# Expert-choice FFN: issuing the last expert's output-row move from the combine stage, with the move made a shared helper

A Trainium2 kernel in raw Bass, reviewed for correctness before it was run.

## The reference

~~~python
import numpy as np
import jax
import jax.numpy as jnp
def _softmax(x, axis=-1):
    return jax.nn.softmax(x, axis=axis)
def _gelu(x):
    return jax.nn.gelu(x, approximate=True)
def _silu(x):
    return jax.nn.silu(x)
def _sigmoid(x):
    return jax.nn.sigmoid(x)
def _layernorm(x, axis=-1, eps=1e-05):
    m = jnp.mean(x, axis=axis, keepdims=True)
    v = jnp.var(x, axis=axis, keepdims=True)
    return (x - m) / jnp.sqrt(v + eps)
def _scatter_add(tgt, idx, src, axis=0):
    return tgt.at[idx].add(src)
def _segment_sum(src, seg, n):
    return jax.ops.segment_sum(src, seg, n)
kernel_name = 'mk_hybrid_d1_jaxref_r8_50ffb7'
def setup_inputs(seed: int=0):
    np.random.seed(seed)
    _w = jnp.asarray
    def _L0_attn_a_setup():
        import jax, jax.numpy as jnp
        import numpy as np
        import math
        NUM_BUCKETS = 32
        MAX_DISTANCE = 128
        HEADS = 16
        D_MODEL = 128
        def _relative_position_bucket(rel_pos, num_buckets=NUM_BUCKETS, max_distance=MAX_DISTANCE):
            n = jnp.maximum(-rel_pos, 0)
            max_exact = num_buckets // 2
            is_small = n < max_exact
            val_large = max_exact + (jnp.log(jnp.maximum(n, 1).astype(jnp.float32) / max_exact) / math.log(max_distance / max_exact) * (num_buckets - max_exact)).astype(jnp.int32)
            val_large = jnp.minimum(val_large, num_buckets - 1)
            return jnp.where(is_small, n, val_large)
        key = jax.random.key(seed)
        ks = jax.random.split(key, 7)
        d = D_MODEL
        s = 1.0 / math.sqrt(d)
        x = jax.random.normal(ks[0], (2, 256, d), dtype=jnp.float32)
        Wq = jax.random.normal(ks[1], (d, d), dtype=jnp.float32) * s
        Wk = jax.random.normal(ks[2], (d, d), dtype=jnp.float32) * s
        Wv = jax.random.normal(ks[3], (d, d), dtype=jnp.float32) * s
        Wo = jax.random.normal(ks[4], (d, d), dtype=jnp.float32) * s
        bo = jnp.zeros((d,), dtype=jnp.float32)
        rel_emb = jax.random.normal(ks[5], (NUM_BUCKETS, HEADS), dtype=jnp.float32) * 0.02
        return {'x': x, 'Wq': Wq, 'Wk': Wk, 'Wv': Wv, 'Wo': Wo, 'bo': bo, 'rel_emb': rel_emb}
    _L0_attn_a_in = _L0_attn_a_setup()
    def _L0_attn_b_setup():
        import jax, jax.numpy as jnp
        import numpy as np
        HEADS = 16
        DIM_HEAD = 64
        ROT_DIM = 32
        SCALE = DIM_HEAD ** (-0.5)
        def _rope(x):
            n = x.shape[2]
            inv_freq = 1.0 / 10000.0 ** (jnp.arange(0, ROT_DIM, 2, dtype=jnp.float32) / ROT_DIM)
            ang = jnp.arange(n, dtype=jnp.float32)[:, None] * inv_freq[None, :]
            cos, sin = (jnp.cos(ang), jnp.sin(ang))
            x_rot, x_pass = (x[..., :ROT_DIM], x[..., ROT_DIM:])
            x1 = x_rot[..., 0::2]
            x2 = x_rot[..., 1::2]
            y1 = x1 * cos - x2 * sin
            y2 = x2 * cos + x1 * sin
            y = jnp.stack([y1, y2], axis=-1).reshape(x_rot.shape)
            return jnp.concatenate([y, x_pass], axis=-1)
        key = jax.random.key(seed)
        ks = jax.random.split(key, 5)
        b, n, d = (4, 256, 128)
        inner = HEADS * DIM_HEAD
        return {'queries': jax.random.normal(ks[0], (b, n, d), jnp.float32), 'Wq': jax.random.normal(ks[1], (d, inner), jnp.float32) * d ** (-0.5), 'Wkv': jax.random.normal(ks[2], (d, 2 * inner), jnp.float32) * d ** (-0.5), 'Wout': jax.random.normal(ks[3], (inner, d), jnp.float32) * inner ** (-0.5), 'bout': jnp.zeros((d,), jnp.float32)}
    _L0_attn_b_in = _L0_attn_b_setup()
    def _L0_ffn_setup():
        import jax, jax.numpy as jnp
        import numpy as np
        B, S, D = (4, 512, 128)
        E, F_EXP = (16, 256)
        F_C = 2.0
        F_SH = 256
        key = jax.random.key(seed)
        ks = jax.random.split(key, 8)
        s = 0.02
        return {'hidden_states': jax.random.normal(ks[0], (B, S, D), jnp.float32), 'gate_w': jax.random.normal(ks[1], (E, D), jnp.float32) * s, 'Wg': jax.random.normal(ks[2], (E, F_EXP, D), jnp.float32) * s, 'Wu': jax.random.normal(ks[3], (E, F_EXP, D), jnp.float32) * s, 'Wd': jax.random.normal(ks[4], (E, D, F_EXP), jnp.float32) * s, 'Ws_g': jax.random.normal(ks[5], (F_SH, D), jnp.float32) * s, 'Ws_u': jax.random.normal(ks[6], (F_SH, D), jnp.float32) * s, 'Ws_d': jax.random.normal(ks[7], (D, F_SH), jnp.float32) * s}
    _L0_ffn_in = _L0_ffn_setup()
    _d = {'L0_attn_a_x': _L0_attn_a_in['x'], 'L0_attn_a_Wq': _L0_attn_a_in['Wq'], 'L0_attn_a_Wk': _L0_attn_a_in['Wk'], 'L0_attn_a_Wv': _L0_attn_a_in['Wv'], 'L0_attn_a_Wo': _L0_attn_a_in['Wo'], 'L0_attn_a_bo': _L0_attn_a_in['bo'], 'L0_attn_a_rel_emb': _L0_attn_a_in['rel_emb'], 'L0_attn_b_Wq': _L0_attn_b_in['Wq'], 'L0_attn_b_Wkv': _L0_attn_b_in['Wkv'], 'L0_attn_b_Wout': _L0_attn_b_in['Wout'], 'L0_attn_b_bout': _L0_attn_b_in['bout'], 'L0_ffn_gate_w': _L0_ffn_in['gate_w'], 'L0_ffn_Wg': _L0_ffn_in['Wg'], 'L0_ffn_Wu': _L0_ffn_in['Wu'], 'L0_ffn_Wd': _L0_ffn_in['Wd'], 'L0_ffn_Ws_g': _L0_ffn_in['Ws_g'], 'L0_ffn_Ws_u': _L0_ffn_in['Ws_u'], 'L0_ffn_Ws_d': _L0_ffn_in['Ws_d']}
    _x0 = _d['L0_attn_a_x']
    _d['L0_attn_a_x'] = jax.random.normal(jax.random.fold_in(jax.random.key(seed), 1), (16, 256, 128), dtype=_x0.dtype)
    del _x0
    return _d
def reference(L0_attn_a_x, L0_attn_a_Wq, L0_attn_a_Wk, L0_attn_a_Wv, L0_attn_a_Wo, L0_attn_a_bo, L0_attn_a_rel_emb, L0_attn_b_Wq, L0_attn_b_Wkv, L0_attn_b_Wout, L0_attn_b_bout, L0_ffn_gate_w, L0_ffn_Wg, L0_ffn_Wu, L0_ffn_Wd, L0_ffn_Ws_g, L0_ffn_Ws_u, L0_ffn_Ws_d):
    def _L0_attn_a_ref(x, Wq, Wk, Wv, Wo, bo, rel_emb):
        import jax, jax.numpy as jnp
        import numpy as np
        import math
        NUM_BUCKETS = 32
        MAX_DISTANCE = 128
        HEADS = 16
        D_MODEL = 128
        def _relative_position_bucket(rel_pos, num_buckets=NUM_BUCKETS, max_distance=MAX_DISTANCE):
            n = jnp.maximum(-rel_pos, 0)
            max_exact = num_buckets // 2
            is_small = n < max_exact
            val_large = max_exact + (jnp.log(jnp.maximum(n, 1).astype(jnp.float32) / max_exact) / math.log(max_distance / max_exact) * (num_buckets - max_exact)).astype(jnp.int32)
            val_large = jnp.minimum(val_large, num_buckets - 1)
            return jnp.where(is_small, n, val_large)
        b, n, d = x.shape
        h = HEADS
        dh = d // h
        scale = dh ** (-0.5)
        q = (x @ Wq).reshape(b, n, h, dh).transpose(0, 2, 1, 3)
        k = (x @ Wk).reshape(b, n, h, dh).transpose(0, 2, 1, 3)
        v = (x @ Wv).reshape(b, n, h, dh).transpose(0, 2, 1, 3)
        sim = jnp.einsum('bhid,bhjd->bhij', q, k) * scale
        pos = jnp.arange(n, dtype=jnp.int32)
        rel_pos = pos[None, :] - pos[:, None]
        buckets = _relative_position_bucket(rel_pos)
        bias = rel_emb[buckets]
        sim = sim + jnp.transpose(bias, (2, 0, 1))[None]
        mask_value = -jnp.finfo(sim.dtype).max
        causal_mask = jnp.triu(jnp.ones((n, n), dtype=bool), k=1)
        sim = jnp.where(causal_mask[None, None], mask_value, sim)
        attn = jax.nn.softmax(sim, axis=-1)
        out = jnp.einsum('bhij,bhjd->bhid', attn, v)
        out = out.transpose(0, 2, 1, 3).reshape(b, n, d)
        return out @ Wo + bo
    def _L0_attn_b_ref(queries, Wq, Wkv, Wout, bout):
        import jax, jax.numpy as jnp
        import numpy as np
        HEADS = 16
        DIM_HEAD = 64
        ROT_DIM = 32
        SCALE = DIM_HEAD ** (-0.5)
        def _rope(x):
            n = x.shape[2]
            inv_freq = 1.0 / 10000.0 ** (jnp.arange(0, ROT_DIM, 2, dtype=jnp.float32) / ROT_DIM)
            ang = jnp.arange(n, dtype=jnp.float32)[:, None] * inv_freq[None, :]
            cos, sin = (jnp.cos(ang), jnp.sin(ang))
            x_rot, x_pass = (x[..., :ROT_DIM], x[..., ROT_DIM:])
            x1 = x_rot[..., 0::2]
            x2 = x_rot[..., 1::2]
            y1 = x1 * cos - x2 * sin
            y2 = x2 * cos + x1 * sin
            y = jnp.stack([y1, y2], axis=-1).reshape(x_rot.shape)
            return jnp.concatenate([y, x_pass], axis=-1)
        b, n, _ = queries.shape
        q = queries @ Wq
        kv = queries @ Wkv
        k, v = jnp.split(kv, 2, axis=-1)
        split_heads = lambda t: t.reshape(b, n, HEADS, DIM_HEAD).transpose(0, 2, 1, 3)
        q, k, v = (split_heads(q), split_heads(k), split_heads(v))
        q, k = (_rope(q), _rope(k))
        sim = jnp.einsum('bhid,bhjd->bhij', q, k) * SCALE
        attn = jax.nn.softmax(sim, axis=-1)
        out = jnp.einsum('bhij,bhjd->bhid', attn, v)
        out = out.transpose(0, 2, 1, 3).reshape(b, n, HEADS * DIM_HEAD)
        return out @ Wout + bout
    def _L0_ffn_ref(hidden_states, gate_w, Wg, Wu, Wd, Ws_g, Ws_u, Ws_d):
        import jax, jax.numpy as jnp
        import numpy as np
        B, S, D = (4, 512, 128)
        E, F_EXP = (16, 256)
        F_C = 2.0
        F_SH = 256
        b, s, d = hidden_states.shape
        e = gate_w.shape[0]
        cap = int(s * F_C / e)
        logits = jnp.einsum('bsd,ed->bse', hidden_states, gate_w)
        scores = jax.nn.softmax(logits, axis=-1).transpose(0, 2, 1)
        topk_w, topk_idx = jax.lax.top_k(scores, cap)
        x_tok = jnp.take_along_axis(hidden_states[:, None, :, :], topk_idx[..., None], axis=2)
        g = jnp.einsum('becd,efd->becf', x_tok, Wg)
        u = jnp.einsum('becd,efd->becf', x_tok, Wu)
        h = jax.nn.gelu(g, approximate=False) * u
        eo = jnp.einsum('becf,edf->becd', h, Wd) * topk_w[..., None]
        offs = (jnp.arange(b) * s)[:, None, None]
        flat_idx = (topk_idx + offs).reshape(-1)
        flat = jnp.zeros((b * s, d), hidden_states.dtype)
        flat = flat.at[flat_idx].add(eo.reshape(-1, d))
        out = flat.reshape(b, s, d)
        gs = jnp.einsum('bsd,fd->bsf', hidden_states, Ws_g)
        us = jnp.einsum('bsd,fd->bsf', hidden_states, Ws_u)
        shared = jnp.einsum('bsf,df->bsd', jax.nn.gelu(gs, approximate=False) * us, Ws_d)
        return out + shared
    x = L0_attn_a_x
    x = x + _L0_attn_a_ref(_layernorm(x, axis=-1), L0_attn_a_Wq, L0_attn_a_Wk, L0_attn_a_Wv, L0_attn_a_Wo, L0_attn_a_bo, L0_attn_a_rel_emb)
    x = x + _L0_ffn_ref(_layernorm(x, axis=-1), L0_ffn_gate_w, L0_ffn_Wg, L0_ffn_Wu, L0_ffn_Wd, L0_ffn_Ws_g, L0_ffn_Ws_u, L0_ffn_Ws_d)
    x = x + _L0_attn_b_ref(_layernorm(x, axis=-1), L0_attn_b_Wq, L0_attn_b_Wkv, L0_attn_b_Wout, L0_attn_b_bout)
    x = x + _L0_ffn_ref(_layernorm(x, axis=-1), L0_ffn_gate_w, L0_ffn_Wg, L0_ffn_Wu, L0_ffn_Wd, L0_ffn_Ws_g, L0_ffn_Ws_u, L0_ffn_Ws_d)
    return x
_drawn_inputs = setup_inputs
def setup_inputs(seed=0):
    import zlib
    import numpy as np
    out = dict(_drawn_inputs(seed))
    spreads = {'L0_attn_a_bo': (0.0, 0.1), 'L0_attn_b_bout': (0.0, 0.1)}
    factors = {'L0_attn_a_rel_emb': 8.0,
     'L0_ffn_gate_w': 8.0,
     'L0_ffn_Wg': 8.0,
     'L0_ffn_Wu': 8.0,
     'L0_ffn_Wd': 8.0,
     'L0_ffn_Ws_g': 3.611,
     'L0_ffn_Ws_u': 3.548,
     'L0_ffn_Ws_d': 3.559}
    for name, (base, spread) in spreads.items():
        noise = np.random.default_rng([zlib.crc32(name.encode()), seed]).standard_normal(out[name].shape)
        drawn = base * np.exp(spread * noise) if base else spread * noise
        out[name] = jnp.asarray(drawn.astype(out[name].dtype))
    for name, factor in factors.items():
        out[name] = (out[name] * factor).astype(out[name].dtype)
    return out
~~~

## The kernel before

This version passed the check below.

Parts that the change does not touch are left out, as marked.

~~~python
import math
from contextlib import ExitStack, contextmanager
import numpy as np
import concourse.bass as bass
from concourse import mybir
F32 = mybir.dt.float32
F32R = mybir.dt.float32r
BF16 = mybir.dt.bfloat16
ALU = mybir.AluOpType
ACT = mybir.ActivationFunctionType
AX = mybir.AxisListType
NB = 16
N = 256
D = 128
NH = 2
NT = NB * NH
EPS = 1e-5
BIG = 1.0e38
@contextmanager
def semaphores(nc, tag, names):
    held = {n: nc.alloc_semaphore(tag + n) for n in names.split()}
    yield held
# ... lines 23 to 58 left out
def causal_attention(nc, ctx, x, ident, x_in, wq, wk, wv, wo, bo, rel_emb, buckets):
    H, DH = 16, 8
    GROUPS, GH = 4, 4
    SCALE = DH ** -0.5
    LT, LP, LN_ = 3, 6, 8
    PARTS = [(0, 2), (1, 1), (2, 0), (0, 1), (1, 0), (0, 0)]
    RUNS = [(5, 1), (3, 2), (0, 3)]
    place_of = lambda side, p: p if side == 0 else 2 - p
    KR = DH * len(PARTS)
    def sb(name, shape, dt=F32):
        return ctx.enter_context(nc.sbuf_tensor("a_" + name, shape, dt))
    def bank(name):
        return ctx.enter_context(nc.psum_tensor("a_" + name, [128, 512], F32))
# ... lines 72 to 93 left out
    parts = nc.dram_tensor("a_parts", (2, 2, 3, DH, H, N), BF16)
    SKEW = 8
    scratch = nc.dram_tensor("a_bias_by_distance", (SKEW, H, 384), F32)
    S, PT = [bank("S0"), bank("S1")], [bank("PT0"), bank("PT1")]
    OT, ON, QK, M = bank("OT"), bank("ON"), bank("QK"), bank("M")
# ... lines 99 to 103 left out
    N_EV_ACT = 4
    DRAIN = 14
    B_STEP, W_STEP = 10, 12
    X_STEP = 1
    LOOPS = (NB - 2) // 2
# ... lines 109 to 117 left out
    def tile(b, half):
        return bass.ds(2 * b + half, 1)
    def real(b):
        return not (isinstance(b, int) and b < 0)
    blk = ctx.enter_context(nc.Block())
    @blk.sync
    def _(sp):
        for n, w in enumerate((wq, wk, wv, wo)):
# ... lines 126 to 135 left out
        def pack(b, par):
            def at(side, p):
                return ((par * 2 + side) * 3 + place_of(side, p)) * DH * H * N
            def store(p):
                sp.wait_ge(s[f"q{p + 1}"], b + 1)
                for side in range(2):
                    out = bass.AP(tensor=parts, offset=at(side, p), ap=[[N, H], [H * N, DH], [1, N]])
                    sp.dma_start(out, part[p][:, N * side:N * side + N]).then_inc(s[f"kept{p}"], 16)
            def load(run):
                m, count = RUNS[run]
                sp.wait_ge(s[f"kept{run}"], 32 * (b + 1))
                for side in range(2):
                    src = bass.AP(tensor=parts, offset=at(side, PARTS[m][side]), ap=[[H * N, DH * count], [N, H], [1, N]])
                    sp.dma_start(qk_pack[side][par][DH * m:DH * (m + count), :, :], src).then_inc(s["packed"], 16)
            store(0)
# ... lines 151 to 161 left out
    def _(pool):
# ... lines 163 to 177 left out
        def prep(b):
# ... lines 179 to 183 left out
            pool.wait_ge(s["xn_r"], b + 1)
            nc.gpsimd.tensor_tensor(x[:, bass.ds(2 * b, 2), :], x[:, bass.ds(2 * b, 2), :],
                                    bo_all[:, :].rearrange("p (a d) -> p a d", a=1).broadcast_to([128, NH, D]),
                                    ALU.add).then_inc(s["xb"], 1)
# ... lines 188 to 196 left out
    def _(pe):
# ... lines 198 to 201 left out
        def transpose_x(b):
# ... lines 203 to 206 left out
            for half in range(NH):
                last = nc.tensor.transpose(M[:, 128 * half:128 * half + 128], xn[:, half, :], ident[:, :])
            last.then_inc(s["xt"], 1)
        def project(b):
# ... lines 211 to 233 left out
        def transpose_p(b, h):
# ... lines 235 to 244 left out
            for c in range(3):
                last = nc.tensor.transpose(PT[h % 2][:, TB[c]:TB[c] + 128], prob[h % 4][:, 128 * c:128 * c + 128],
                                           ident[:, :])
            last.then_inc(s["tr"], 1)
        TB = (0, 128, 256)
# ... lines 250 to 261 left out
        def turn_o(b, j):
            pe.wait_ge(s["ots"], GROUPS * b + j + 1)
            need(pe, s["o"], GROUPS * b + j)
            for half in range(NH):
                last = nc.tensor.transpose(ON[:, 128 * half:128 * half + 128], o_t[:, 128 * half:128 * half + 128],
                                           ident[:, :])
            last.then_inc(s["on"], 1)
        def turn_back(b, free_of):
            pe.wait_ge(s["o"], GROUPS * (b + 1))
            need(pe, s["vs"], free_of)
            for half in range(NH):
                last = nc.tensor.transpose(M[:, 128 * half:128 * half + 128], o[:, half, :], ident[:, :])
            last.then_inc(s["of"], 1)
        def project_out(b):
# ... lines 276 to 308 left out
    def _(act):
# ... lines 310 to 349 left out
        for i in range(0, 128, SKEW):
            skewed = bass.AP(tensor=scratch, offset=127 - i, ap=[[H * 384 - 1, SKEW], [384, H], [1, 256]])
            act.dma_start(bias[i:i + SKEW, :, :], skewed).then_inc(s["bias_loaded"], 16)
        def iteration(b, par, attend, prep):
# ... lines 354 to 376 left out
    def _(dve):
# ... lines 378 to 455 left out
        def iteration(b, par, attend, prep):
            for step in range(H if attend else DRAIN):
# ... lines 458 to 472 left out
                if step == W_STEP and real(b - 1):
                    dve.wait_ge(s["wo"], b)
                    dve.wait_ge(s["xb"], b)
                    tiles = bass.ds(2 * (b - 1), 2)
                    nc.vector.tensor_tensor(x[:, tiles, :], x[:, tiles, :], M[:, 0:N].rearrange("p (t d) -> p t d", t=NH),
                                            ALU.add).then_inc(s["x_done"], 1)
# ... lines 479 to 488 left out
    return not isinstance(b, int) or 0 <= b < count
def expert_choice_ffn(nc, tag, x, ident, gate_w, wg, wu, wd, ws_g, ws_u, ws_d, slots):
    E, F, CAP = 16, 256, 32
    FT = F // 128
    EC = E * CAP
    JE = 128 // CAP
    NJ = E // JE
    BG = 128 // E
    NG = NB // BG
    with ExitStack() as ctx:
        def sb(name, shape, dt=F32):
            return ctx.enter_context(nc.sbuf_tensor(tag + name, shape, dt))
        logits = sb("logits", [128, NH, NB, E])
        weight = sb("weight", [128, NH, NB, E])
        place = sb("place", [128, NH, NB, E])
        slot = sb("slot", [128, CAP])
        xn_all = sb("xn_all", [128, NT, D])
        with ExitStack() as sub:
            normalise_and_share(nc, tag + "s_", sub, x, ident, gate_w, ws_g, ws_u, ws_d, slots, logits, xn_all, slot,
                                E, F, FT, CAP)
        with ExitStack() as sub:
            route(nc, tag + "r_", sub, ident, logits, weight, place, E, CAP, BG, NG)
        with ExitStack() as mid:
            eo_all = mid.enter_context(nc.sbuf_tensor(tag + "eo_all", [128, NB, NJ, D], F32))
            eo = [mid.enter_context(nc.sbuf_tensor(tag + f"eo{u}", [128, NB * CAP // 128, D], F32)) for u in range(2)]
            moved = mid.enter_context(semaphores(nc, tag, "moved0 moved1"))
            with ExitStack() as sub:
                xg_hi = sub.enter_context(nc.sbuf_tensor(tag + "xg_hi", [128, E, NB, CAP], F32R))
                xg_lo = sub.enter_context(nc.sbuf_tensor(tag + "xg_lo", [128, E, NB, CAP], F32R))
                weights = ExpertWeights(nc, tag + "w_", sub, wg, wu, wd, F, FT)
                with ExitStack() as inner:
                    gather(nc, tag + "g_", inner, xn_all, place, slot, xg_hi, xg_lo, weights, E, CAP)
                with ExitStack() as inner:
                    experts(nc, tag + "e_", inner, xg_hi, xg_lo, weights, eo, eo_all, moved, E, F, FT, CAP)
            with ExitStack() as sub:
                combine(nc, tag + "c_", sub, x, ident, place, weight, slot, eo_all, moved, E, CAP, NJ)
def normalise_and_share(nc, tag, ctx, x, ident, gate_w, ws_g, ws_u, ws_d, slots, logits, xn_all, slot, E, F, FT, CAP):
    sb = lambda name, shape, dt=F32: ctx.enter_context(nc.sbuf_tensor(tag + name, shape, dt))
    bank = lambda name: ctx.enter_context(nc.psum_tensor(tag + name, [128, 512], F32))
    C = 2 * F + E
    w_in, w_hi, w_lo = sb("w_in", [128, C]), sb("w_hi", [128, C], F32R), sb("w_lo", [128, C], F32R)
    w_down = sb("w_down", [128, FT, D])
    consts, gate = sb("consts", [128, 2]), sb("gate", [128, 1])
    stat, mv, rstd = sb("stat", [128, NH, 6]), sb("mv", [128, 2, NH, 2]), sb("rstd", [128, 2, 2, NH])
    xn = [sb(f"xn{u}", [128, NH, D]) for u in range(2)]
    xt_hi = [sb(f"xt_hi{u}", [128, N], F32R) for u in range(2)]
    xt_lo = [sb(f"xt_lo{u}", [128, N], F32R) for u in range(2)]
    act_g = [sb(f"act_g{u}", [128, FT, N]) for u in range(2)]
    hid = [sb(f"hid{u}", [128, FT, N]) for u in range(2)]
    XT, G, U = ([bank(n + str(u)) for u in range(2)] for n in ("XT", "G", "U"))
    L, Y = bank("L"), bank("Y")
    names = "w_loaded d_loaded split ready mv veps rstd prep xn kept xt xth xtl gu lg lgc gel hid y xadd"
    s = ctx.enter_context(semaphores(nc, tag, names))
    blk = ctx.enter_context(nc.Block())
    DEPTH, LEAD = 5, 6
    @blk.sync
    def _(sp):
        for src, at in ((ws_g, 0), (ws_u, F), (gate_w, 2 * F)):
            sp.dma_start(w_in[:, at:at + src.shape[1]], src).then_inc(s["w_loaded"], 16)
        sp.dma_start(slot[:, :], slots.rearrange("(a c) -> a c", a=1).broadcast_to([128, CAP])).then_inc(s["d_loaded"], 16)
        sp.dma_start(w_down[:, :, :], ws_d.rearrange("(t p) d -> p t d", p=128)).then_inc(s["d_loaded"], 16)
    @blk.gpsimd
    def _(pool):
        nc.gpsimd.memset(consts[:, 0:1], EPS)
        nc.gpsimd.memset(consts[:, 1:2], -0.5).then_inc(s["ready"], 1)
        pool.wait_ge(s["ready"], 1)
        def iteration(it, par):
            if within(it, NB):
                pool.wait_ge(s["mv"], it + 1)
                need(pool, s["xn"], it - 1)
                rstd_tiles(nc, pool, mv[:, par], consts, rstd[:, par], s["veps"], it + 1).then_inc(s["rstd"], 1)
            b = it - 1
            if within(b, NB):
                pool.wait_ge(s["xn"], b + 1)
                nc.gpsimd.tensor_copy(xn_all[:, bass.ds(2 * b, NH), :], xn[1 - par][:, :, :]).then_inc(s["kept"], 1)
        pipelined(pool, iteration, NB, DEPTH, LEAD)
        pool.wait_ge(s["kept"], NB)
    @blk.vector
    def _(dve):
        def iteration(it, par):
            b = it - 5
            if within(b, NB):
                dve.wait_ge(s["y"], b + 1)
                nc.vector.tensor_tensor(x[:, bass.ds(2 * b, NH), :], x[:, bass.ds(2 * b, NH), :],
                                        Y[:, 0:N].rearrange("p (t d) -> p t d", t=NH), ALU.add).then_inc(s["xadd"], 1)
            b = it - 4
# ... lines 575 to 600 left out
    def _(act):
        act.wait_ge(s["w_loaded"], 48)
        nc.scalar.copy(w_hi[:, :], w_in[:, :]).then_inc(s["split"], 1)
        def iteration(it, par):
            b = it - 3
            if within(b, NB):
# ... lines 607 to 610 left out
                act.wait_ge(s["lg"], b + 1)
                nc.scalar.copy(logits[:, :, bass.ds(b, 1), :].rearrange("p t a e -> p t (a e)"),
                               L[:, 0:NH * E].rearrange("p (t e) -> p t e", t=NH)).then_inc(s["lgc"], 1)
            b = it - 1
# ... lines 615 to 620 left out
    def _(pe):
        def iteration(it, par):
# ... lines 623 to 653 left out
            if within(b, NB):
                pe.wait_ge(s["xn"], b + 1)
                need(pe, s["xtl"], b - 1)
                for half in range(NH):
                    last = nc.tensor.transpose(XT[1 - par][:, 128 * half:128 * half + 128], xn[1 - par][:, half, :],
                                               ident[:, :])
                last.then_inc(s["xt"], 1)
        pipelined(pe, iteration, NB, DEPTH, LEAD)
def route(nc, tag, ctx, ident, logits, weight, place, E, CAP, BG, NG):
    sb = lambda name, shape, dt=F32: ctx.enter_context(nc.sbuf_tensor(tag + name, shape, dt))
# ... lines 664 to 668 left out
    W = [ctx.enter_context(nc.psum_tensor(tag + f"W{g}", [128, 512], F32)) for g in range(NG)]
    P = [ctx.enter_context(nc.psum_tensor(tag + f"P{g}", [128, 512], F32)) for g in range(NG)]
# ... lines 671 to 679 left out
    def _(pe):
        pe.wait_ge(s["weighed"], 1)
        for g in range(NG):
            for half in range(NH):
                tiles = weight[:, half, BG * g:BG * (g + 1), :].rearrange("p b e -> p (b e)")
                last = nc.tensor.transpose(W[g][:, 128 * half:128 * half + 128], tiles, ident[:, :])
            last.then_inc(s["turned"], 1)
        for g in range(NG):
            pe.wait_ge(s["back"], g + 1)
            for half in range(NH):
                last = nc.tensor.transpose(P[g][:, 128 * half:128 * half + 128], ranked[:, g, 128 * half:128 * half + 128],
                                           ident[:, :])
            last.then_inc(s["turned"], 1)
    @blk.vector
    def _(dve):
# ... lines 695 to 704 left out
        link(nc.vector.reciprocal(total[:, 1, :], total[:, 0, :]))
        nc.vector.tensor_tensor(flat(weight), low[:, :, :], over(total[:, 1, :]), ALU.mult).then_inc(s["weighed"], 1)
        for g in range(NG):
            dve.wait_ge(s["turned"], g + 1)
# ... lines 709 to 723 left out
        for g in range(NG):
            dve.wait_ge(s["turned"], NG + g + 1)
            for half in range(NH):
                tiles = place[:, half, BG * g:BG * (g + 1), :].rearrange("p b e -> p (b e)")
                nc.vector.tensor_copy(tiles, P[g][:, 128 * half:128 * half + 128])
def is_in_slot(nc, out, place, slot, half, b, E, CAP):
    at = place[:, half, bass.ds(b, 1), :].rearrange("p a (e b) -> p (a e) b", b=1).broadcast_to([128, E, CAP])
    all_slots = slot[:, :].rearrange("p (a c) -> p a c", a=1).broadcast_to([128, E, CAP])
    return nc.vector.tensor_tensor(out, at, all_slots, ALU.is_equal)
class ExpertWeights:
    SETS, SPLITS = 4, 2
    EARLY = 2
    def __init__(self, nc, tag, ctx, wg, wu, wd, F, FT):
        sb = lambda name, shape, dt=F32: ctx.enter_context(nc.sbuf_tensor(tag + name, shape, dt))
# ... lines 738 to 743 left out
    def load_gates(self, sp, e, u):
        for k, w in enumerate((self.wg, self.wu)):
            sp.dma_start(self.w_in[u][:, k, :], w[bass.ds(e, 1), :, :].rearrange("a p f -> p (a f)")).then_inc(self.s[f"w_in{u}"], 16)
    def load_down(self, sp, e, u):
        sp.dma_start(self.w_down[u][:, :, :], self.wd[bass.ds(e, 1), :, :].rearrange("a (t p) d -> p (a t) d", p=128)).then_inc(self.s[f"wd{u}"], 16)
    def split_high(self, act, u, turn):
        act.wait_ge(self.s[f"w_in{u}"], 32 * (turn + 1))
# ... lines 751 to 755 left out
def gather(nc, tag, ctx, xn_all, place, slot, xg_hi, xg_lo, weights, E, CAP):
    sb = lambda name, shape, dt=F32: ctx.enter_context(nc.sbuf_tensor(tag + name, shape, dt))
    bank = lambda name: ctx.enter_context(nc.psum_tensor(tag + name, [128, 512], F32))
# ... lines 759 to 761 left out
    XH, XL = ([bank(n + str(u)) for u in range(2)] for n in ("XH", "XL"))
    s = ctx.enter_context(semaphores(nc, tag, "hi lo hot got outh outl"))
    blk = ctx.enter_context(nc.Block())
    DEPTH, LEAD = 2, 4
    @blk.sync
    def _(sp):
        for e in range(weights.EARLY):
# ... lines 769 to 771 left out
    def _(pool):
        def iteration(it, par):
            if within(it, NB):
                pool.wait_ge(s["hi"], it + 1)
                need(pool, s["got"], it - 1)
                nc.gpsimd.tensor_tensor(xs_lo[par][:, :, :], xn_all[:, bass.ds(2 * it, NH), :],
                                        xs_hi[par][:, :, :].bitcast(F32), ALU.subtract).then_inc(s["lo"], 1)
            if isinstance(it, int) and NB <= it < NB + weights.EARLY:
# ... lines 780 to 782 left out
    def _(act):
        def iteration(it, par):
            if within(it, NB):
                need(act, s["got"], it - 1)
                nc.scalar.copy(xs_hi[par][:, :, :], xn_all[:, bass.ds(2 * it, NH), :]).then_inc(s["hi"], 1)
            if isinstance(it, int) and 2 <= it < 2 + weights.EARLY:
                weights.split_high(act, it - 2, 0)
            b = it - 2
            if within(b, NB):
                act.wait_ge(s["got"], b + 1)
                nc.scalar.copy(xg_hi[:, :, bass.ds(b, 1), :].rearrange("p e a c -> p e (a c)"),
                               XH[par][:, :].rearrange("p (e c) -> p e c", c=CAP)).then_inc(s["outh"], 1)
                nc.scalar.copy(xg_lo[:, :, bass.ds(b, 1), :].rearrange("p e a c -> p e (a c)"),
                               XL[par][:, :].rearrange("p (e c) -> p e c", c=CAP)).then_inc(s["outl"], 1)
        pipelined(act, iteration, NB, DEPTH, LEAD)
    @blk.vector
    def _(dve):
        def iteration(it, par):
            if within(it, NB):
                need(dve, s["got"], it - 1)
                for half in range(NH):
                    last = is_in_slot(nc, hot[par][half][:, :, :], place, slot, half, it, E, CAP)
                last.then_inc(s["hot"], 1)
        pipelined(dve, iteration, NB, DEPTH, LEAD)
    @blk.tensor
    def _(pe):
        def iteration(it, par):
            if within(it, NB):
                for n in ("hot", "lo"):
                    pe.wait_ge(s[n], it + 1)
                need(pe, s["outh"], it - 1)
                need(pe, s["outl"], it - 1)
                for out, xs in ((XH[par], xs_hi[par]), (XL[par], xs_lo[par])):
                    for half in range(NH):
                        last = nc.tensor.matmul(out[:, :], xs[:, half, :], hot[par][half][:, :, :],
                                                start=(half == 0), stop=(half == NH - 1))
                last.then_inc(s["got"], 1)
        pipelined(pe, iteration, NB, DEPTH, LEAD)
def experts(nc, tag, ctx, xg_hi, xg_lo, weights, eo, eo_all, moved, E, F, FT, CAP):
    S = NB * CAP
    ST = S // 128
    UNROLL = 4
    sb = lambda name, shape, dt=F32: ctx.enter_context(nc.sbuf_tensor(tag + name, shape, dt))
    bank = lambda name: ctx.enter_context(nc.psum_tensor(tag + name, [128, 512], F32))
    w_hi, w_lo, w_down = weights.w_hi, weights.w_lo, weights.w_down
    act_g = sb("act_g", [128, FT, S])
    hid = [sb(f"hid{u}", [128, FT, S]) for u in range(2)]
    G, U, Y = ([bank(n + str(t)) for t in range(2)] for n in ("G", "U", "Y"))
    s = ctx.enter_context(semaphores(nc, tag, "gu gel hid y eo"))
    blk = ctx.enter_context(nc.Block())
    def turns(eng, iteration):
        for e in range(UNROLL):
            iteration(e, e, 0)
        with eng.Fori(1, E // UNROLL) as i:
            for u in range(UNROLL):
                iteration(UNROLL * i + u, u, i)
        iteration(E, 0, E // UNROLL)
    def half_count(e, u, i):
        return (UNROLL // 2) * i + u // 2 + 1
    @blk.sync
    def _(sp):
        def load(e, u, i):
            a, c = values(sp, e, e - 3)
            need(sp, weights.s["w_lo"], c)
            weights.load_gates(sp, a, u)
            need(sp, s["y"], c)
            weights.load_down(sp, a, u)
        def move(u, i):
            for r in range(4):
                sp.dma_start(eo_all[CAP * u:CAP * u + CAP, r::4, bass.ds(i, 1), :].rearrange("p b a d -> p b (a d)"),
                             eo[u % 2][CAP * r:CAP * r + CAP, :, :]).then_inc(moved[f"moved{u % 2}"], 16)
        def iteration(e, u, i):
            if not (isinstance(e, int) and e + 2 >= E):
                load(e + 2, (u + 2) % UNROLL, i + (u + 2) // UNROLL)
            if not (isinstance(e, int) and e == 0):
                v, = values(sp, e)
                sp.wait_ge(s["eo"], v)
                move((u - 1) % UNROLL, i - 1 if u == 0 else i)
        for e in range(UNROLL):
            iteration(e, e, 0)
        with sp.Fori(1, E // UNROLL - 1) as i:
            for u in range(UNROLL):
                iteration(UNROLL * i + u, u, i)
        for e in range(E - UNROLL, E):
            iteration(e, e % UNROLL, E // UNROLL - 1)
        sp.wait_ge(s["eo"], E)
        move(UNROLL - 1, E // UNROLL - 1)
    @blk.scalar
    def _(act):
        def iteration(e, u, i):
            if within(e, E) and not (isinstance(e, int) and e < weights.EARLY):
                act.wait_ge(s["gu"], FT * (e - 1))
                weights.split_high(act, u, i)
            e, u = e - 1, (u - 1) % UNROLL
            if within(e, E):
                for t in range(FT):
                    act.wait_ge(s["gu"], FT * e + t + 1)
                    need(act, s["hid"], FT * (e - 1) + t + 1)
                    nc.scalar.activation(act_g[:, t, :], G[t][:, :], ACT.Gelu).then_inc(s["gel"], 1)
        turns(act, iteration)
    @blk.gpsimd
    def _(pool):
        def iteration(e, u, i):
            if within(e, E) and not (isinstance(e, int) and e < weights.EARLY):
                weights.split_low(pool, e, u)
        turns(pool, iteration)
    @blk.vector
    def _(dve):
        def down(e, u, i):
            dve.wait_ge(s["y"], e + 1)
            n = half_count(e, u, i)
            need(dve, moved[f"moved{u % 2}"], 64 * (n - 1))
            nc.vector.tensor_copy(eo[u % 2][:, :, :], Y[u % 2][:, :].rearrange("p (t d) -> p t d", t=ST)).then_inc(s["eo"], 1)
        def iteration(e, u, i):
            if not (isinstance(e, int) and e == 0):
                e1, u1 = e - 1, (u - 1) % UNROLL
                for t in range(FT):
                    dve.wait_ge(s["gel"], FT * e1 + t + 1)
                    need(dve, s["y"], e1 - 1)
                    nc.vector.tensor_tensor(hid[u1 % 2][:, t, :], act_g[:, t, :], U[t][:, :], ALU.mult).then_inc(s["hid"], 1)
            if not (isinstance(e, int) and e < 2):
                u2 = (u - 2) % UNROLL
                down(e - 2, u2, i - 1 if u < 2 else i)
        turns(dve, iteration)
        down(E - 1, UNROLL - 1, E // UNROLL - 1)
    @blk.tensor
    def _(pe):
        def down(e, u, i):
            pe.wait_ge(s["hid"], FT * (e + 1))
            pe.wait_ge(weights.s[f"wd{u}"], 16 * (i + 1))
            need(pe, s["eo"], e - 1)
            for st in range(ST):
                for t in range(FT):
                    last = nc.tensor.matmul(Y[u % 2][:, D * st:D * st + D], hid[u % 2][:, t, 128 * st:128 * st + 128],
                                            w_down[u][:, t, :], start=(t == 0), stop=(t == FT - 1))
            last.then_inc(s["y"], 1)
        def iteration(e, u, i):
            if within(e, E):
                pe.wait_ge(weights.s["w_lo"], e + 1)
                hi = xg_hi[:, bass.ds(e, 1), :, :].rearrange("p a b c -> p (a b c)")
                lo = xg_lo[:, bass.ds(e, 1), :, :].rearrange("p a b c -> p (a b c)")
                for t in range(FT):
                    need(pe, s["hid"], FT * (e - 1) + t + 1)
                    for k, bank_ in enumerate((G[t], U[t])):
                        cols = slice(128 * t, 128 * t + 128)
                        nc.tensor.matmul(bank_[:, :], w_hi[u % 2][:, k, cols], hi, start=True, stop=False)
                        nc.tensor.matmul(bank_[:, :], w_hi[u % 2][:, k, cols], lo, start=False, stop=False)
                        last = nc.tensor.matmul(bank_[:, :], w_lo[u % 2][:, k, cols], hi, start=False, stop=True)
                    last.then_inc(s["gu"], 1)
            if not (isinstance(e, int) and e == 0):
                down(e - 1, (u - 1) % UNROLL, i - 1 if u == 0 else i)
        turns(pe, iteration)
def combine(nc, tag, ctx, x, ident, place, weight, slot, eo_all, moved, E, CAP, NJ):
    sb = lambda name, shape, dt=F32: ctx.enter_context(nc.sbuf_tensor(tag + name, shape, dt))
    bank = lambda name: ctx.enter_context(nc.psum_tensor(tag + name, [128, 512], F32))
    hot = [sb(f"hot{u}", [128, NH, E, CAP]) for u in range(2)]
    mix = [sb(f"mix{u}", [128, NH, E, CAP]) for u in range(2)]
    mix_t = [sb(f"mix_t{u}", [128, NJ, N]) for u in range(2)]
    T = [[bank(f"T{u}{k}") for k in range(2)] for u in range(2)]
    Y = [bank(f"Y{u}") for u in range(2)]
    s = ctx.enter_context(semaphores(nc, tag, "hot mix t0 t1 ta tv y xadd"))
    blk = ctx.enter_context(nc.Block())
    DEPTH, LEAD = 4, 6
    @blk.gpsimd
    def _(pool):
        def iteration(it, par):
            if within(it, NB):
                pool.wait_ge(s["hot"], it + 1)
                need(pool, s["t1"], it - 1)
                w = weight[:, :, bass.ds(it, 1), :].rearrange("p t a e -> p t e a").broadcast_to([128, NH, E, CAP])
                nc.gpsimd.tensor_tensor(mix[par][:, :, :, :], hot[par][:, :, :, :], w, ALU.mult).then_inc(s["mix"], 1)
        pipelined(pool, iteration, NB, DEPTH, LEAD)
    @blk.vector
    def _(dve):
        def iteration(it, par):
            if within(it, NB):
                need(dve, s["mix"], it - 1)
                for half in range(NH):
                    last = is_in_slot(nc, hot[par][:, half, :, :], place, slot, half, it, E, CAP)
                last.then_inc(s["hot"], 1)
            b = it - 2
            if within(b, NB):
                dve.wait_ge(s["t1"], b + 1)
                need(dve, s["y"], b - 1)
                nc.vector.tensor_copy(mix_t[par][:, 2:4, :], T[par][1][:, :].rearrange("p (j s) -> p j s", j=2)).then_inc(s["tv"], 1)
            b = it - 4
            if within(b, NB):
                dve.wait_ge(s["y"], b + 1)
                nc.vector.tensor_tensor(x[:, bass.ds(2 * b, NH), :], x[:, bass.ds(2 * b, NH), :],
                                        Y[par][:, 0:N].rearrange("p (t d) -> p t d", t=NH), ALU.add).then_inc(s["xadd"], 1)
        pipelined(dve, iteration, NB, DEPTH, LEAD)
    @blk.scalar
    def _(act):
        def iteration(it, par):
            b = it - 2
            if within(b, NB):
                act.wait_ge(s["t0"], b + 1)
                need(act, s["y"], b - 1)
                nc.scalar.copy(mix_t[par][:, 0:2, :], T[par][0][:, :].rearrange("p (j s) -> p j s", j=2)).then_inc(s["ta"], 1)
        pipelined(act, iteration, NB, DEPTH, LEAD)
    @blk.tensor
    def _(pe):
        def iteration(it, par):
            b = it - 1
            if within(b, NB):
                pe.wait_ge(s["mix"], b + 1)
                for k, (freed, signal) in enumerate((("ta", "t0"), ("tv", "t1"))):
                    need(pe, s[freed], b - 1)
                    for j in range(2 * k, 2 * k + 2):
                        for half in range(NH):
                            at = N * (j % 2) + 128 * half
                            last = nc.tensor.transpose(
                                T[1 - par][k][:, at:at + 128],
                                mix[1 - par][:, half, 4 * j:4 * j + 4, :].rearrange("p e c -> p (e c)"), ident[:, :])
                    last.then_inc(s[signal], 1)
            b = it - 3
            if isinstance(b, int) and b == 0:
                for u in range(2):
                    pe.wait_ge(moved[f"moved{u}"], 64 * E // 2)
            if within(b, NB):
                pe.wait_ge(s["ta"], b + 1)
                pe.wait_ge(s["tv"], b + 1)
                need(pe, s["xadd"], b - 1)
                for half in range(NH):
                    for j in range(NJ):
                        rows = eo_all[:, bass.ds(b, 1), j, :].rearrange("p a d -> p (a d)")
                        last = nc.tensor.matmul(Y[1 - par][:, D * half:D * half + D],
                                                mix_t[1 - par][:, j, 128 * half:128 * half + 128], rows,
                                                start=(j == 0), stop=(j == NJ - 1))
                last.then_inc(s["y"], 1)
        pipelined(pe, iteration, NB, DEPTH, LEAD)
def rotary_attention(nc, ctx, x, ident, wqk, wv, wout, bout, cos, sin):
    H, DH = 16, 64
    PAIRS = H // 2
    W = 2 * N
    LT, LS, LP, LO = 2, 5, 5, 6
    def sb(name, shape, dt=F32):
        return ctx.enter_context(nc.sbuf_tensor("b_" + name, shape, dt))
    def bank(name):
        return ctx.enter_context(nc.psum_tensor("b_" + name, [128, 512], F32))
    CW = 3 * H * DH
    VC = 2 * H * DH
    FIRST = 512
    W_PARTS = (slice(0, FIRST), slice(FIRST, VC), slice(VC, CW))
# ... lines 1027 to 1046 left out
    S, PT = [bank("S0"), bank("S1")], [bank("PT0"), bank("PT1")]
    OT, M, QK, VY = bank("OT"), bank("M"), bank("QK"), bank("VY")
# ... lines 1049 to 1051 left out
    LOOPS = (NB - 2) // 2
    DRAIN = 10
# ... lines 1054 to 1072 left out
    LR, LH = 1, 3
    X_STEP = 4
    V_STEPS = (8, 10, 12, 14)
    Y_STEP = 6
    blk = ctx.enter_context(nc.Block())
    @blk.sync
    def _(sp):
        sp.dma_start(w_in[:, 0:FIRST], wqk[:, 0:FIRST]).then_inc(s["w0_loaded"], 16)
# ... lines 1081 to 1087 left out
    def _(pool):
# ... lines 1089 to 1095 left out
        def prep_x(b):
            pool.wait_ge(s["xn"], b + 1)
            nc.gpsimd.tensor_tensor(x[:, bass.ds(2 * b, 2), :], x[:, bass.ds(2 * b, 2), :],
                                    b_all[:, :].rearrange("p (a d) -> p a d", a=1).broadcast_to([128, NH, D]),
                                    ALU.add).then_inc(s["xb"], 1)
# ... lines 1101 to 1130 left out
    def _(pe):
        def transpose_x(b):
            pe.wait_ge(s["xn"], b + 1)
            need(pe, s["sw"], PAIRS * b)
            for half in range(NH):
                last = nc.tensor.transpose(QK[:, 128 * half:128 * half + 128], xn[:, half, :], ident[:, :])
            last.then_inc(s["xt"], 1)
        def project(b, p, bank=QK, banks=1):
# ... lines 1139 to 1166 left out
        def transpose_p(b, h):
            pe.wait_ge(s["ex"], H * b + h + 1)
            need(pe, s["pt"], H * b + h - 1)
            for t in range(NH):
                for kt in range(NH):
                    last = nc.tensor.transpose(PT[h % 2][:, N * kt + 128 * t:N * kt + 128 * t + 128],
                                               prob[h % 4][:, t, 128 * kt:128 * kt + 128], ident[:, :])
            last.then_inc(s["tr"], 1)
        def attend_v(b, par, p):
# ... lines 1176 to 1185 left out
        def turn_sums(b, p):
            pe.wait_ge(s["rw"], PAIRS * b + p + 1)
            need(pe, s["nts"], PAIRS * b + p)
            for t in range(NH):
                last = nc.tensor.transpose(M[:, 128 * t:128 * t + 128],
                                           r_wide[p % 2][:, t, :, :].rearrange("p h d -> p (h d)"), ident[:, :])
            last.then_inc(s["nt"], 1)
        def project_out(b):
# ... lines 1194 to 1286 left out
    def _(dve):
# ... lines 1288 to 1339 left out
        def iteration(b, par, attend, prep):
            for step in range(H if attend else DRAIN):
                if attend:
                    greatest(b, step)
                if step == Y_STEP + 1 and not (isinstance(b, int) and b == 0):
                    dve.wait_ge(s["y"], b)
                    dve.wait_ge(s["xb"], b)
                    tiles = bass.ds(2 * (b - 1), 2)
                    nc.vector.tensor_tensor(x[:, tiles, :], x[:, tiles, :], VY[:, 0:N].rearrange("p (t d) -> p t d", t=NH),
                                            ALU.add).then_inc(s["xadd"], 1)
# ... lines 1350 to 1375 left out
def load_constants(nc, x, x_in, ident, ident_in, with_x):
    with nc.semaphore("ident_loaded") as loaded, nc.Block() as blk:
        @blk.sync
        def _(sp):
            sp.dma_start(ident[:, :], ident_in).then_inc(loaded, 16)
            if with_x:
                sp.dma_start(x[:, :, :], x_in.rearrange("b (t p) d -> p (b t) d", p=128)).then_inc(loaded, 16)
            sp.wait_ge(loaded, 32 if with_x else 16)
def store(nc, x, out):
    with nc.semaphore("stored") as stored, nc.Block() as blk:
        @blk.sync
        def _(sp):
            sp.dma_start(out.rearrange("b (t p) d -> p (b t) d", p=128), x[:, :, :]).then_inc(stored, 16)
            sp.wait_ge(stored, 16)
def build(nc, t, out, parts=("a", "f1", "b", "f2")):
    with ExitStack() as top:
        x = top.enter_context(nc.sbuf_tensor("tokens", [128, NT, D], F32))
        ident = top.enter_context(nc.sbuf_tensor("identity", [128, 128], F32))
        load_constants(nc, x, t["x"], ident, t["ident"], parts[0] != "a")
        for part in parts:
            if part == "a":
                with ExitStack() as ctx:
                    causal_attention(nc, ctx, x, ident, t["x"], t["a_wq"], t["a_wk"], t["a_wv"], t["a_wo"], t["a_bo"],
                                     t["rel_emb"], t["buckets"])
            elif part == "b":
                with ExitStack() as ctx:
                    rotary_attention(nc, ctx, x, ident, t["b_wqk"], t["b_wv"], t["b_wout"], t["b_bout"], t["cos"], t["sin"])
            else:
                expert_choice_ffn(nc, part + "_", x, ident, t["gate_w"], t["wg"], t["wu"], t["wd"], t["ws_g"], t["ws_u"],
                                  t["ws_d"], t["slots"])
        store(nc, x, out)
# ... lines 1407 to 1416 left out
def constants():
    cos, sin = rotation()
    return {"ident": np.eye(128, dtype=np.float32), "buckets": distance_buckets(), "cos": cos, "sin": sin,
            "slots": np.arange(1, 33, dtype=np.float32)}
def laid_out(i):
# ... lines 1422 to 1430 left out
def kernel(**inputs):
# ... lines 1432 to 1435 left out
    tensors = {n: nc.dram_tensor(n, a.shape, mybir.dt.from_np(a.dtype), kind="ExternalInput").ap()
               for n, a in arrays.items()}
    out = nc.dram_tensor("out", (NB, N, D), F32, kind="ExternalOutput").ap()
# ... lines 1439 to 1441 left out
~~~

## The change

The expert stage copies each expert's output from PSUM to one of two `eo` buffers, and SP then spreads it by DMA into `eo_all`, where the combine stage multiplies it. The change lifts that move into a helper, `move_rows`, and issues the last expert's four DMAs at the start of the combine block instead of at the end of the experts block. The SP queue no longer waits for expert 15 inside the experts block. The DMAs then run under the first combine iterations, which do not yet read `eo_all`.

~~~diff
--- before.py
+++ after.py
@@ -520,9 +520,9 @@
                     gather(nc, tag + "g_", inner, xn_all, place, slot, xg_hi, xg_lo, weights, E, CAP)
                 with ExitStack() as inner:
                     experts(nc, tag + "e_", inner, xg_hi, xg_lo, weights, eo, eo_all, moved, E, F, FT, CAP)
             with ExitStack() as sub:
-                combine(nc, tag + "c_", sub, x, ident, place, weight, slot, eo_all, moved, E, CAP, NJ)
+                combine(nc, tag + "c_", sub, x, ident, place, weight, slot, eo, eo_all, moved, E, CAP, NJ)
 def normalise_and_share(nc, tag, ctx, x, ident, gate_w, ws_g, ws_u, ws_d, slots, logits, xn_all, slot, E, F, FT, CAP):
     sb = lambda name, shape, dt=F32: ctx.enter_context(nc.sbuf_tensor(tag + name, shape, dt))
     bank = lambda name: ctx.enter_context(nc.psum_tensor(tag + name, [128, 512], F32))
     C = 2 * F + E
@@ -817,8 +817,12 @@
                         last = nc.tensor.matmul(out[:, :], xs[:, half, :], hot[par][half][:, :, :],
                                                 start=(half == 0), stop=(half == NH - 1))
                 last.then_inc(s["got"], 1)
         pipelined(pe, iteration, NB, DEPTH, LEAD)
+def move_rows(sp, eo, eo_all, moved, CAP, u, i):
+    for r in range(128 // CAP):
+        sp.dma_start(eo_all[CAP * u:CAP * u + CAP, r::4, bass.ds(i, 1), :].rearrange("p b a d -> p b (a d)"),
+                     eo[u % 2][CAP * r:CAP * r + CAP, :, :]).then_inc(moved[f"moved{u % 2}"], 16)
 def experts(nc, tag, ctx, xg_hi, xg_lo, weights, eo, eo_all, moved, E, F, FT, CAP):
     S = NB * CAP
     ST = S // 128
     UNROLL = 4
@@ -846,28 +850,22 @@
             need(sp, weights.s["w_lo"], c)
             weights.load_gates(sp, a, u)
             need(sp, s["y"], c)
             weights.load_down(sp, a, u)
-        def move(u, i):
-            for r in range(4):
-                sp.dma_start(eo_all[CAP * u:CAP * u + CAP, r::4, bass.ds(i, 1), :].rearrange("p b a d -> p b (a d)"),
-                             eo[u % 2][CAP * r:CAP * r + CAP, :, :]).then_inc(moved[f"moved{u % 2}"], 16)
         def iteration(e, u, i):
             if not (isinstance(e, int) and e + 2 >= E):
                 load(e + 2, (u + 2) % UNROLL, i + (u + 2) // UNROLL)
             if not (isinstance(e, int) and e == 0):
                 v, = values(sp, e)
                 sp.wait_ge(s["eo"], v)
-                move((u - 1) % UNROLL, i - 1 if u == 0 else i)
+                move_rows(sp, eo, eo_all, moved, CAP, (u - 1) % UNROLL, i - 1 if u == 0 else i)
         for e in range(UNROLL):
             iteration(e, e, 0)
         with sp.Fori(1, E // UNROLL - 1) as i:
             for u in range(UNROLL):
                 iteration(UNROLL * i + u, u, i)
         for e in range(E - UNROLL, E):
             iteration(e, e % UNROLL, E // UNROLL - 1)
-        sp.wait_ge(s["eo"], E)
-        move(UNROLL - 1, E // UNROLL - 1)
     @blk.scalar
     def _(act):
         def iteration(e, u, i):
             if within(e, E) and not (isinstance(e, int) and e < weights.EARLY):
@@ -931,9 +929,9 @@
                     last.then_inc(s["gu"], 1)
             if not (isinstance(e, int) and e == 0):
                 down(e - 1, (u - 1) % UNROLL, i - 1 if u == 0 else i)
         turns(pe, iteration)
-def combine(nc, tag, ctx, x, ident, place, weight, slot, eo_all, moved, E, CAP, NJ):
+def combine(nc, tag, ctx, x, ident, place, weight, slot, eo, eo_all, moved, E, CAP, NJ):
     sb = lambda name, shape, dt=F32: ctx.enter_context(nc.sbuf_tensor(tag + name, shape, dt))
     bank = lambda name: ctx.enter_context(nc.psum_tensor(tag + name, [128, 512], F32))
     hot = [sb(f"hot{u}", [128, NH, E, CAP]) for u in range(2)]
     mix = [sb(f"mix{u}", [128, NH, E, CAP]) for u in range(2)]
@@ -942,8 +940,11 @@
     Y = [bank(f"Y{u}") for u in range(2)]
     s = ctx.enter_context(semaphores(nc, tag, "hot mix t0 t1 ta tv y xadd"))
     blk = ctx.enter_context(nc.Block())
     DEPTH, LEAD = 4, 6
+    @blk.sync
+    def _(sp):
+        move_rows(sp, eo, eo_all, moved, CAP, (E - 1) % 4, (E - 1) // 4)
     @blk.gpsimd
     def _(pool):
         def iteration(it, par):
             if within(it, NB):
~~~

## The check

The check is the build for the chip, then a run in the instruction-level simulator with its race detector on. The run must end, and the outputs must be finite and agree with the reference within bounds. The ways it can end:

A. it passes
B. a data race: two accesses to the same memory (SBUF, PSUM or DRAM) that nothing orders, a PSUM bank conflict among them
C. a semaphore race: a wait that different increments can meet, or an increment or clear that is not ordered with a wait and can change what the wait sees
D. deadlock or hang: instructions wait on each other for ever, whether the build finds the cycle, the simulator stops, or the run times out
E. NaN or inf turns up in an output or on the way
F. wrong values: finite, but they differ from the reference by more than the check allows
G. a read of memory that was never written or still holds another tile's data, or an access out of bounds
H. the build refuses the kernel: no space, an operand or instruction that the hardware rules do not allow, or a check of the builder such as low-precision accumulation
I. the chip stops the program with an error

## The review, before the run

**`eo[1]`: the DVE write of expert 15 against the DMA that now reads it.** This is the riskiest place. DVE writes the buffer in `down(E - 1, UNROLL - 1, E // UNROLL - 1)`. The old SP code waited with `sp.wait_ge(s["eo"], E)`, and that wait is gone. The new `move_rows` in `combine` has no wait at all; the end of the experts block orders the two.

The unchanged code shows whether that is enough. In `combine`, the last DVE add into `x` increments `xadd` to 16, while PE waits at most for 14 (`need(pe, s["xadd"], b - 1)`, b = 15). `store` then reads `x` by an SP DMA in the next block, with no wait on DVE. That is the same pattern: a DVE write, a block end, an SP DMA read. It passed in the earlier version.

`pool.wait_ge(s["kept"], NB)` in `normalise_and_share` hints that GpSimd may need an explicit wait before a block ends. No GpSimd write feeds this move.

**Counts on `moved`.**
- Each move is 4 DMAs of 16, so 64 per expert.
- Even experts: 8 × 64 = 512 on `moved0`, all issued in `experts`. The last is expert 14, at e = 15.
- Odd experts: 7 × 64 = 448 on `moved1` in `experts`, plus 64 from `combine`, which makes 512.
- PE waits for `64 * E // 2` = 512 on each at b = 0, before its first read of `eo_all`. It needs every increment, so no partial count can release it.
- DVE's last wait is `64 * (n - 1)` with n = half_count(15, 3, 3) = 8, so 448. It is met by experts 1 to 13 and does not depend on the deferred move.

**Deadlock.** SP in `combine` waits for nothing before issuing. PE's wait is at it = 3, a static iteration because LEAD is 6. DVE, ACT and GpSimd do not wait on `moved` in this stage. No cycle is found.

**Indices.** `(E - 1) % 4` = 3 and `(E - 1) // 4` = 3, the same arguments as the old `move(UNROLL - 1, E // UNROLL - 1)`. The destination is partitions 96–127 at j = 3; the source is `eo[1]`, rows 32r to 32r+31. `range(128 // CAP)` is 4, as before. Moves inside the loop keep `i - 1 if u == 0 else i`.

**Lifetime of `eo` and `eo_all`.** Both are entered on `mid`, which closes after `combine`. The `hot`, `mix` and `mix_t` tensors can reuse `xg_hi`, `xg_lo` and the weights, but not `eo`. PE's 512 waits also show that the DMA reads of `eo` have ended before that space is given to the next part.

**Semaphore `eo`.** It still reaches 16, now with no wait for the last increment. PE waits up to 14 and SP up to 15. Other semaphores already end this way (`xadd`; `outh` and `outl` in `gather`), so its release after the block is not a new pattern.

**PSUM.** The last DVE read of `Y[1]` is no longer covered by SP's wait. Combine's PE may write that bank later. The block end orders them, as it already orders the last ACT reads of the XH/XL banks in `gather` before PE writes in `experts`.

**Build.** Call and signature of `combine` agree (`slot, eo, eo_all, moved`), and `moved` is held on `mid`. No new allocation or operand shape appears, and the first sync body in `combine` uses a DMA form already accepted.

**Numerics.** The same bytes are moved, so results are unchanged.

The place that deserves the least trust is the unguarded `move_rows` in `combine`, which rests on the block end completing DVE's last copy.

A 92%, B 4%, C 1%, D 1%, E 0.3%, F 0.7%, G 0.5%, H 0.4%, I 0.1%.

Forecast: A.

## The result

The version passed the check.

## Which parts matter

Each of these was run through the same check:

- the change without its part at lines 850 to 853 (from `def move(u, i):`) of the kernel before: passed the check

## Why

The change holds because the end of the experts block orders expert 15's copy before the new DMA, and PE's existing wait covers the DMA's result.

**DVE write of `eo[1]`, then the DMA read.** Expert 15 is copied by `down(E - 1, UNROLL - 1, E // UNROLL - 1)`. The removed `sp.wait_ge(s["eo"], E)` used to order that copy before the move. Now SP's highest `eo` wait inside the block is 15, and the sixteenth increment is met by no wait.

The version ran with the race detector on and passed, so the detector accepted the pair as ordered. The earlier kernel already relied on the same shape. In `combine`, PE waits for at most 14 on `xadd`, so the adds for b = 14 and b = 15 are covered by no wait shown. Yet `store` reads `x` by an SP DMA in the next block. Issuing `move_rows` inside the experts block without the wait would have left that read unordered against the DVE copy (not run).

**DMA write of `eo_all`, then the PE read.** Even experts contribute 8 × 64 = 512 to `moved0`, all issued in `experts`. Odd experts contribute 7 × 64 = 448 to `moved1` there, and `combine` adds 64.

PE's `pe.wait_ge(moved[f"moved{u}"], 64 * E // 2)` asks for 512 on both before its first matmul from `eo_all`. It needs every increment, so it stayed correct when the last move changed block. A wait of 448 on `moved1` would let PE read partitions 96–127 at j = 3 too early (not run). A DMA whose completion crosses the block end is not new: the old final move also had its completion awaited only in `combine`.

**DVE's reuse of `eo[1]`.** Before expert 15, n = (4 // 2) × 3 + 3 // 2 + 1 = 8, so DVE needs 64 × 7 = 448. The odd experts from 1 to 13 supply exactly that. Had this wait needed the deferred move, DVE could not have finished the experts block, while the move stood after it in code: a deadlock (not run).

**Lifetimes.** `eo`, `eo_all` and `moved` are all entered on `mid`, which closes after `combine`. The tensors `hot`, `mix` and `mix_t` therefore cannot take the space of `eo`. Had `eo` been allocated inside `experts`, its space would no longer have been held while the deferred DMA read it (not run). PE's 512 waits also put the DMA reads before `mid` closes.

**Arguments.** `(E - 1) % 4` and `(E - 1) // 4` are both 3, as in the old `move(UNROLL - 1, E // UNROLL - 1)`. `128 // CAP` is 4, the old trip count.

**What the evidence leaves open.** The run with the old `def move(u, i):` kept also passed. With its callers already switched to `move_rows`, that definition is unused, so the run shows only that deleting it is immaterial. It does not test the removed wait or the new place of the move. The code behind `nc.Block` is not printed, so that its end holds SP until DVE has finished is inferred from the passes, and how it does so is not shown. No run measures whether the change saves time.

## On a chip

The pass shows that the simulator takes DVE's copy as ordered before SP's DMA; no chip run is shown. The Trainium skill's PSUM page says that an increment on a trailing nop can fire while earlier engine work is still in flight, and that a drain waits until the engine is idle, so on a chip the order depends on how what stands between the two blocks is lowered, which is not printed.

## The review in hindsight

The forecast was right. The deciding step was to look past the missing `eo` wait to an unchanged place that has the same need: the last DVE adds into `x`, the block end, then the SP DMA in `store`. Since that version had passed, the same order could be taken as enough for `move_rows` as well in this check.

The count of 448 + 64 on `moved1` against PE's 512 closed the other half. The check that DVE's last wait is 448, and so does not need the deferred move, closed the deadlock.

No real flaw shows. The review could have added that the old final move already had its completion awaited across the same block end, which makes the DMA half of the change less new than it looks. The hint it saw in `pool.wait_ge(s["kept"], NB)` remains unexplained by the code printed, and it rightly limited this to GpSimd work that does not feed the move.

## What to carry to other kernels

When a DMA moves from the end of one block to the start of the next and drops its wait, ask what still orders it after the producer, and look for an unchanged place in a passing kernel that relies on the same order; where the pass was in the simulator, it does not show that a chip keeps that order. Then recount the completion semaphore over both blocks: check that the consumer's wait, or that of an engine it is ordered after, needs every increment of the DMAs whose data it reads, and that no wait in the earlier block needs the moved ones. Check that the source buffer, the destination and the semaphore all live until the later block has waited for completion.
